# A change to a kernel

A Trainium2 kernel in raw Bass. Each change is traced through the code before it is run; then its result is given, and at the end why.

## The inputs

From the reference program:

~~~python
kernel_name = 'mk_decoder_preln_d2_seqx_r4_38a69a'
~~~

The reference program's inputs, by name, type and shape:

~~~text
x: float32 [8, 256, 256]
ctx_768: float32 [8, 256, 192]
L0_attn_Wq: float32 [4, 256, 256]
L0_attn_bq: float32 [4, 256]
L0_attn_Wk: float32 [4, 256, 256]
L0_attn_bk: float32 [4, 256]
L0_attn_Wv: float32 [4, 256, 256]
L0_attn_bv: float32 [4, 256]
L0_attn_Wo: float32 [4, 256, 256]
L0_attn_bo: float32 [4, 256]
L0_attn_W1: float32 [4, 256, 1024]
L0_attn_b1: float32 [4, 1024]
L0_attn_W2: float32 [4, 1024, 256]
L0_attn_b2: float32 [4, 256]
L0_attn_g1: float32 [4, 256]
L0_attn_be1: float32 [4, 256]
L0_attn_g2: float32 [4, 256]
L0_attn_be2: float32 [4, 256]
L0_attn_gf: float32 [256]
L0_attn_bef: float32 [256]
L0_xattn_Wv: float32 [128, 256]
L0_xattn_bv: float32 [128]
L0_xattn_Wt: float32 [128, 192]
L0_xattn_bt: float32 [128]
L0_ffn_gate_w: float32 [256, 8]
L0_ffn_w0: float32 [256, 256]
L0_ffn_b0: float32 [256]
L0_ffn_w1: float32 [256, 256]
L0_ffn_b1: float32 [256]
L1_attn_in_proj_w: float32 [1024, 256]
L1_attn_in_proj_b: float32 [1024]
L1_attn_conv_w: float32 [512, 1, 4]
L1_attn_conv_b: float32 [512]
L1_attn_x_proj_w: float32 [96, 512]
L1_attn_dt_proj_w: float32 [512, 64]
L1_attn_dt_proj_b: float32 [512]
L1_attn_out_proj_w: float32 [256, 512]
L1_attn_out_proj_b: float32 [256]
L1_attn_A_log: float32 [512, 16]
L1_attn_D: float32 [512]
L1_xattn_Wq: float32 [256, 512]
L1_xattn_Wk: float32 [192, 512]
L1_xattn_Wv: float32 [192, 512]
L1_xattn_Wo: float32 [512, 256]
L1_xattn_bo: float32 [256]
L1_ffn_Wr: float32 [256, 8]
L1_ffn_br: float32 [8]
L1_ffn_W1: float32 [8, 256, 1024]
L1_ffn_b1: float32 [8, 1024]
L1_ffn_W2: float32 [8, 1024, 256]
L1_ffn_b2: float32 [8, 256]
~~~

## The kernel

This version passes the check below. Parts that the changes do not touch are left out, as marked.

~~~python
import numpy as np
import concourse.bass as bass
from concourse import mybir
from contextlib import ExitStack
F32 = mybir.dt.float32
BF16 = mybir.dt.bfloat16
I32 = mybir.dt.int32
I16 = mybir.dt.int16
ALU = mybir.AluOpType
ACT = mybir.ActivationFunctionType
AX = mybir.AxisListType.X
P = 128
B, S, D = 8, 256, 256
N = B * S
NT = N // P
KC = D // P
PAIRS = B // 2
TT = 4
W = TT * P
L, H, HD, FF = 4, 16, 16, 1024
# ... lines 21 to 24 left out
DI, NS, DTR, KCONV = 512, 16, 64, 4
BC = 2 * NS
IC = DI // P
NG = 2
UNITS = NS // NG * IC
# ... lines 30 to 32 left out
NE, EF, CAP = 8, 1024, N * 2 // 8
SIM_EPS = 1e-8
NORM_MIN = 1e-30
DECAY_TOP = 1.0 - 2.0 ** -15
DECAY_STEPS = 2.0 ** 15
DECAY_MID = DECAY_STEPS - 0.5 - 2.0 ** -9
SCALE = QD ** -0.5
ATTN_STEPS, FFN_STEPS = 4, 12
BLOCKS, SLOTS = 6, 12
# ... lines 42 to 47 stand in the diff
HEAD = "AAAAAAVVAAVVVVVAA"
HEAD_A, HEAD_V = HEAD.count("A"), HEAD.count("V")
LATE, LATE_X = 10, 2
C_ID, C_TRI, C_STRICT, C_ONES, C_BD = 0, 128, 256, 384, 512
# ... lines 52 to 55 left out
C_ALL = C_LOWER + NE * NE
# ... lines 57 to 72 left out
class Steps:
    def __init__(self, eng, sem):
        self.eng, self.sem, self.base, self.n = eng, sem, 0, 0
# ... lines 76 to 92 left out
    def after(self, ins):
        self.passed(self.mark(ins))
    def apart(self, ins):
        self.n += 1
        ins.then_inc(self.sem, 1)
        hold(self.eng, self.sem, self.base + self.n)
def hold(eng, sem, value):
    eng.wait_ge(sem, value)
    eng.sem_inc(HELD[0], 1)
# ... lines 102 to 122 left out
        return p + 1, p, 0 if q is None else q
    return (0, 0, 0) if q is None else (PAIRS, PAIRS, q)
# ... lines 125 to 130 stand in the diff
    def __call__(self, *shape, rows=P):
        n = int(np.prod(shape))
# ... lines 133 to 136 left out
        elif len(shape) == 3:
            part = part.rearrange("p (a b c) -> p a b c", a=shape[0], b=shape[1])
        return part
def decoder(nc, t, out):
    ctx = ExitStack()
    def sem(name):
        return ctx.enter_context(nc.semaphore(name))
    ts = bass.ts
    ARENA = 51 * 1024 + 576
    arena = ctx.enter_context(nc.sbuf_tensor("arena", [P, ARENA], F32))
    keep = Arena(arena, 0)
    xst = keep(NT, D)
    hst = keep(NT, D)
    const = keep(C_ALL)
    stats, mv, ve, rstd = keep(TT, 6), keep(TT, 2), keep(TT), keep(TT)
    lgall = keep(NT, 8)
    ident, tri = const[:, C_ID:C_ID + P], const[:, C_TRI:C_TRI + P]
# ... lines 154 to 181 left out
    w_r = a(KC, NE)
# ... lines 183 to 185 left out
    conv_b, dt_b, skip = cols[:, 26:30], cols[:, 30:34], cols[:, 34:38]
    rows2 = a(4 * D + 2 * D + NE)
    r_gf, r_bef, r_out, r_xo = (rows2[:, i * D:(i + 1) * D] for i in range(4))
    r_pair, r_r = rows2[:, 4 * D:6 * D], rows2[:, 6 * D:6 * D + NE]
    acol = a(IC, NS)
# ... lines 191 to 193 left out
    uh_2, xn, xnT = a(NG, W), a(TT, D), a(KC, W)
    ctxT = a(2, W)
    STAGE = a.at
    dn = xn
    spare = hst[:, (PAIRS - 2) * TT:PAIRS * TT, :].rearrange("p t d -> p (t d)")
# ... lines 199 to 205 stand in the diff
    steps16 = [one.bitcast(I16).rearrange("p (n t) -> p n t", n=NG) for one in (dtr_bc, more)]
    dtr_bc = dtr_bc[0:DTR + BC, :]
    dtr, bc = dtr_bc[0:DTR, :], dtr_bc[DTR:DTR + BC, :]
    late = a.at
    Bs, Cs = zip(*((a(NG, W), a(NG, W)) for _ in range(2)))
# ... lines 211 to 216 stand in the diff
    xpad = arena[:, units_at:units_at + IC * 2 * (S + KCONV - 1)].rearrange("p (c s t) -> p c s t", c=IC, s=2)
    soft_e, soft_l, soft_d, soft_r = chunks_at(units_at), chunks_at(units_at + IC * W), dtx, chunks_at(late + 2 * NG * W)
    qT, kT, vv = a(QC, W), a(QC, W), a(TT, QI)
    mx, nm, sm = a(4, 2), a(4, 2), a(TT, QH)
    pexp, pT = [a(2, S) for _ in range(2)], [a(4, P) for _ in range(2)]
    at2, at2T = a(QI), a(QC, P)
    ctxN = a(W)
# ... lines 224 to 229 left out
    above, level = a(NT, NE, NE), a(NT, NE, NE)
    cnt, sel, top = a(NT, NE), a(NT, NE), [a(NT, NE) for _ in range(2)]
    picked, before, rank = a(NT, NE), a(NT, NE), a(NT, NE)
# ... lines 233 to 240 left out
    xg, xgT, gTe, ye = [a(TT, D) for _ in range(2)], a(KC, W), a(EF // P, W), [a(TT, D) for _ in range(2)]
    back = [a(NT, D) for _ in range(2)]
    assert a.at <= ARENA, a.at
    rows_to = nc.dram_tensor("rows_to_experts", (NE * CAP, D), F32, kind="Internal").ap()
    bc_rows = nc.dram_tensor("bc_rows", (BC, W), F32, kind="Internal").ap()
    rows_back = nc.dram_tensor("rows_from_experts", (NE * CAP, D), F32, kind="Internal").ap()
    pa = [ctx.enter_context(nc.psum_tensor(f"pa{i}", [P, 512], F32)) for i in range(4)]
# ... lines 248 to 261 stand in the diff
    qkv_w_in, wo_in, w1_in, w2_in = sem("qkv_w_in"), sem("wo_in"), sem("w1_in"), sem("w2_in")
    bvo_in, ln1_in, ln2_in = sem("bvo_in"), sem("ln1_in"), sem("ln2_in")
    dve_step, pool_step, act_step = sem("dve_step"), sem("pool_step"), sem("act_step")
# ... lines 265 to 283 left out
    v2_done, v2_out = sem("v2_done"), sem("v2_out")
    proj_added = sem("proj_added")
# ... lines 286 to 292 stand in the diff
    pT_done, pT_out, av2_done, at2_ready, wo2_done = (sem(n) for n in ("pT_done", "pT_out", "av2_done", "at2_ready", "wo2_done"))
    route_done, wo2_out = sem("route_done"), sem("wo2_out")
    u_ready, dtx_ready = sem("u_ready"), sem("dtx_ready")
    at2T_done, at2T_out = sem("at2T_done"), sem("at2T_out")
    xr_ready = sem("xr_ready")
    soft_e_ready, soft_u_ready, abs_ready, relu_ready = sem("soft_e_ready"), sem("soft_u_ready"), sem("abs_ready"), sem("relu_ready")
    logits_ready, sel_ready, rank_done, lt_ready, gexp_ready, places_ready = (
        sem(n) for n in ("logits_ready", "sel_ready", "rank_done", "lt_ready", "gexp_ready", "places_ready"))
# ... lines 301 to 308 left out
    GROUPS = PAIRS + 4 * L * PAIRS + PAIRS
# ... lines 310 to 315 left out
    def _(sp):
        sp.dma_start(const, t["consts"]).then_inc(const_in, 16)
        for p in range(PAIRS):
            sp.dma_start(xst[:, TT * p:TT * p + TT, :],
                         t["x"][p * W:(p + 1) * W, :].rearrange("(t p) d -> p t d", p=P)).then_inc(x_in[p], 16)
        def layer_weights(l, first):
            def after(sem, per_pair):
                if not first:
                    sp.wait_ge(sem, l * PAIRS * per_pair)
# ... lines 325 to 331 left out
            sp.dma_start(vecs[:, V_BV:V_G1, :], t["rows"][l, V_BV:V_G1].partition_broadcast(P)).then_inc(bvo_in, 16)
# ... lines 333 to 335 left out
            sp.dma_start(vecs[:, V_G1:V_B2, :], t["rows"][l, V_G1:V_B2].partition_broadcast(P)).then_inc(ln1_in, 16)
# ... lines 337 to 343 left out
            sp.dma_start(vecs[:, V_B2:, :], t["rows"][l, V_B2:].partition_broadcast(P)).then_inc(ln2_in, 16)
# ... lines 345 to 355 left out
        sp.dma_start(rows2, t["rows2"].partition_broadcast(P)).then_inc(w_in_2, 16)
# ... lines 357 to 364 left out
        def context(p, first, more, done):
            sp.dma_start(first, t["ctxT"][0:P, ts(p, W)]).then_inc(done, 16)
            sp.dma_start(more, t["ctxT"][P:CT, ts(p, W)]).then_inc(done, 16)
# ... lines 368 to 385 stand in the diff
        context(0, ctxN, ctxN_more, ctxn_in)
        for p in range(PAIRS):
# ... lines 388 to 391 left out
        def expert_weights(e, j):
# ... lines 393 to 395 left out
            sp.dma_start(b2e[j], t["L1_ffn_b2"][e].partition_broadcast(P)).then_inc(we_in[j], 16)
# ... lines 397 to 413 left out
        for p in range(PAIRS):
            sp.wait_ge(final_ready, TT * p + TT)
            sp.dma_start(out[p * W:(p + 1) * W, :].rearrange("(t p) d -> p t d", p=P), xst[:, TT * p:TT * p + TT, :]).then_inc(out_done, 16)
        sp.wait_ge(out_done, 16 * PAIRS)
    @block.gpsimd
    def _(pool):
        step = Steps(pool, pool_step)
        def deviations(n, c, k):
            hold(pool, var_ready, n)
            step.apart(nc.gpsimd.tensor_scalar(ve[:, c:c + k], mv[:, c:c + k, 1], LN_EPS, None, ALU.add))
            nc.gpsimd.tensor_tensor(rstd[:, c:c + k], ve[:, c:c + k], mhalf[:, 0:k], ALU.pow).then_inc(rstd_ready, 1)
# ... lines 425 to 429 left out
        nc.gpsimd.tensor_copy(hbuf, hst[:, 0:TT, :]).then_inc(hbuf_ready, 1)
# ... lines 431 to 435 left out
        def layer(n, attn, ffn, end, after):
# ... lines 437 to 439 left out
            if after is not None:
                hold(pool, h_ready, 2 * n + 4)
                hold(pool, ht_done, 2 * n + 2)
                nc.gpsimd.tensor_copy(hbuf, hst[:, ts(after, TT), :]).then_inc(hbuf_ready, 1)
            if ffn:
                groups = 4 * m if end is None else 4 * m + end
# ... lines 446 to 456 left out
            if attn:
# ... lines 458 to 460 left out
                nc.gpsimd.tensor_tensor(xb, hst[:, ts(p, TT), :], row(V_BO, TT), ALU.add).then_inc(xb_ready, 1)
# ... lines 462 to 470 left out
        def send_rows(first, end, places):
# ... lines 472 to 474 left out
            for i in range(first, end):
                if places == 1:
                    pool.wait_ge(av2_done, 16 * (PAIRS - 1) + i + 1)
                for k in range(2):
                    nc.gpsimd.indirect_dma_start(
                        out=rows_to, out_offset=bass.IndirectOffsetOnAxis(ap=into[k][:, i:i + 1], axis=0), in_=hst[:, i, :], in_offset=None,
                        bounds_check=NE * CAP - 1, oob_is_err=False).then_inc(scattered, 16)
        def mixer(p, q, n):
            heads, tails, ends = begun(p, q)
            groups = 3 * heads + tails + ends
# ... lines 485 to 491 stand in the diff
            if p is not None:
                deviations(GROUPS + groups + more + 1, 0, TT)
                more += 1
            if q is not None:
                deviations(GROUPS + groups + more + 1, 0, TT)
                hold(pool, xr_ready, q + 1)
                if p is None:
                    pool.sem_inc(xf_kept, 1)
# ... lines 500 to 508 stand in the diff
            for j in range(2):
                pool.wait_ge(ye_kept[j], 16 * (NE // 2 - 1 + (1 - j if k == 0 else 1)))
            pool.wait_ge(order_ready, 2)
            rows = CAP * (NE - 1 + k)
# ... lines 513 to 518 left out
    def _(act):
        def layer(n, attn, ffn, end, after):
            m = n - 1
            def input_evacuated(n, k):
                act.wait_ge(ht_done, 2 * n + k + 1)
                nc.scalar.copy(hT[:, k, :], po[k][:, :]).then_inc(ht_out, 1)
# ... lines 525 to 533 left out
            if ffn:
                for s in range(2):
                    act.wait_ge(ytr_done, 2 * m + s + 1)
                    nc.scalar.copy(yT[:, :, s * S:(s + 1) * S], pt[s][:, :].rearrange("p (k t) -> p k t", k=KC)).then_inc(ytr_out, 1)
# ... lines 538 to 541 left out
            for half in range(2):
                if ffn:
                    for i in range(FM // 2 * half, FM // 2 * (half + 1)):
                        act.wait_ge(up_done, FM * m + i + 1)
                        nc.scalar.activation(gT[:, i, :], pa[(i + 2) % 4][:, :], ACT.Gelu, bias=b1[:, i:i + 1]).then_inc(gelu_ready, 1)
                if attn and half == 0:
                    for c in range(KC):
                        act.wait_ge(den_done, 2 * n + c + 1)
                        nc.scalar.activation(rden[:, c, :], pt[c][:, :], ACT.Copy, bias=ATT_EPS).then_inc(den_out, 1)
            def scores_copied(s):
# ... lines 552 to 554 left out
                for g in range(4):
                    act.wait_ge(sc_done, 4 * (BLOCKS * n + block) + g + 1)
                    nc.scalar.copy(scm[:, (4 * block + g) % SLOTS, :, :], pa[g][:, :].rearrange("p (h q) -> p h q", h=4)).then_inc(sco_ready, 1)
# ... lines 558 to 566 left out
        a_ = nc.scalar.activation
        step = Steps(act, act_step)
        act.wait_ge(w_in_2, W2_IN)
        a_(acol, acol, ACT.Exp).then_inc(a_exp, 1)
        step.enter()
        def top_gates(first, end, ready):
            act.wait_ge(lt_ready, ready)
            a_(gexp[:, first:end], gexp[:, first:end], ACT.Exp).then_inc(gexp_ready, 1)
        def mixer(p, q, n):
# ... lines 576 to 579 left out
            def projected_square(u, full, square, bias):
                bank = part(u)
                a_(full, bank, ACT.Identity, bias=bias)
                a_(square, bank, ACT.Square, bias=bias).then_inc(head_a, 1)
            def root(u, norm):
                a_(norm, part(u)[:, 0:norm.shape[1]], ACT.Sqrt).then_inc(head_a, 1)
            def rows_out(u, s):
                nc.scalar.copy(xnT[:, :, s * S:(s + 1) * S], part(u).rearrange("p (k t) -> p k t", k=KC)).then_inc(head_a, 1)
# ... lines 588 to 595 left out
            def gate_exp():
                act.wait_ge(head_v, HEAD_V * n + 3)
                a_(lg, lg, ACT.Exp).then_inc(ge_ready, 1)
            def experts_silu():
                for i in range(TT):
                    act.wait_ge(head_v, HEAD_V * n + 4 + i)
                    a_(eb[:, i, :], eb[:, i, :], ACT.Silu).then_inc(sil_ready, 1)
# ... lines 603 to 621 left out
            def x_half(c):
                act.wait_ge(in_done, 8 * n + c + 1)
                a_(xpad[:, c, :, 3:3 + S], x_banks[c][:, :].rearrange("p (s t) -> p s t", s=2), ACT.Identity,
                   bias=in_b[:, c:c + 1]).then_inc(in_out, 1)
            def z_half(c):
                act.wait_ge(in_done, 8 * n + IC + c + 1)
                a_(zs[:, c, :], z_banks[c][:, :], ACT.Silu, bias=in_b[:, IC + c:IC + c + 1]).then_inc(in_out, 1)
            def conv_silu(c):
                act.wait_ge(conv_ready, IC * n + c + 1)
                a_(xs[:, c, :], xs[:, c, :], ACT.Silu).then_inc(xs_ready, 1)
            def late(k, dst, bank):
                act.wait_ge(late_done, LATE * tails + LATE_X * ends + k + 1)
                bank = bank[:, :]
                if len(dst.shape) == 3:
                    bank = bank.rearrange("p (k t) -> p k t", k=KC)
                nc.scalar.copy(dst, bank).then_inc(late_out, 1)
# ... lines 638 to 662 stand in the diff
                act.wait_ge(v2_done, TT * q + m + 1)
                nc.scalar.copy(vv[:, m, :], banks[m][:, :]).then_inc(v2_out, 1)
            def cross(i):
                if i % 2 == 0 and 1 <= i // 2 <= 16:
# ... lines 667 to 671 left out
                    for b in range(2):
                        last = a_(pexp[u % 2][:, b, :], at.score[u % 2][:, b * S:(b + 1) * S], ACT.Exp, bias=nm[:, u % 4, b:b + 1], scale=SCALE,
# ... lines 674 to 678 left out
                if i in VALUE_COPIES and not at.lone:
                    value_out(VALUE_COPIES.index(i), value_banks)
# ... lines 681 to 689 left out
            if p is not None:
                step.at(ACT_STEPS * p + 2)
                for i in range(UNITS):
# ... lines 693 to 699 stand in the diff
                        cross(i)
                    if n is not None:
                        head(i)
            elif n is not None:
                for i in range(UNITS):
# ... lines 705 to 709 left out
                        top_gates(0, NT - TT, 1)
# ... lines 711 to 717 stand in the diff
                cross(UNITS + 1)
            if n is not None:
                x_half(1)
                x_half(2)
                if p is not None:
                    act.wait_ge(ysum_done, UNITS * p + UNITS)
                x_half(3)
                conv_silu(0)
            if crossing:
                cross(UNITS + 3)
            if n is not None:
                conv_silu(1)
                conv_silu(2)
                if p is not None:
                    act.wait_ge(yg_ready, IC * p + IC)
# ... lines 733 to 737 left out
                for c in range(IC):
                    act.wait_ge(dtp_done, IC * n + c + 1)
                    a_(soft_e[:, c, :], dt_banks[c][:, :], ACT.Abs, bias=dt_b[:, c:c + 1]).then_inc(abs_ready, 1)
                act.wait_ge(abs_ready, IC * n + IC)
                halves = [slice(0, IC // 2), slice(IC // 2, IC)]
                for half in halves:
                    a_(soft_e[:, half], soft_e[:, half], ACT.Exp, scale=-1.0).then_inc(soft_e_ready, 1)
                z_half(2)
                z_half(3)
# ... lines 747 to 753 stand in the diff
                    a_(soft_l[:, half], soft_d[:, half], ACT.Ln).then_inc(soft_ready, 1)
            if p is not None:
                for k in range(4):
                    late(routed + k, kT[:, k, :], late_banks[k])
                for s in range(2):
# ... lines 759 to 771 stand in the diff
            for j in range(2):
                for s in range(2):
                    act.wait_ge(tr3_done, 4 * q + 2 * j + s + 1)
                    nc.scalar.copy(xgT[:, :, s * S:(s + 1) * S], pt[s][:, :].rearrange("p (k t) -> p k t", k=KC)).then_inc(tr3_out, 1)
                act.wait_ge(we_in[j], 64 * q + 64)
                for m in range(EF // P):
                    act.wait_ge(up3_done, 16 * q + 8 * j + m + 1)
                    a_(gTe[:, m, :], pa[m % 4][:, :], ACT.Gelu, bias=b1e[j][:, m:m + 1]).then_inc(gelu3_ready, 1)
    @block.vector
    def _(dve):
        step = Steps(dve, dve_step)
        v = nc.vector
        def normalise(n, c, src, dst):
            for i, one in enumerate(src):
# ... lines 786 to 797 left out
        def first_rows(p):
            step.at(p)
            at = [bass.ds(p * TT + i, 1) for i in range(TT)]
            normalise(p + 1, 0, [xst[:, j, :].rearrange("p a d -> p (a d)") for j in at],
                      [hst[:, j, :].rearrange("p a d -> p (a d)") for j in at]).then_inc(h_ready, 2)
# ... lines 803 to 810 left out
        def layer(n, attn, ffn, end, after):
# ... lines 812 to 827 left out
            def capped(j):
                dve.wait_ge(qk_done, 4 * n + j + 1)
                v.tensor_scalar(expq[:, j, :], pa[(j + 2) % 4][:, :], qkb[:, j:j + 1], 0.0, ALU.add, ALU.min).then_inc(min_ready, 1)
# ... lines 831 to 939 left out
        def compared(first, end):
            n = end - first
            lg = lgall[:, first:end, :]
            one, other = lg.unsqueeze(2).broadcast_to([P, n, NE, NE]), lg.unsqueeze(3).broadcast_to([P, n, NE, NE])
# ... lines 944 to 1011 left out
        def mixer(p, q, n):
            heads, tails, ends = begun(p, q)
            step.at(HEAD_STEPS * heads + TAIL_STEPS * tails + CROSS_STEPS * ends)
            groups = GROUPS + 3 * heads + tails + ends
# ... lines 1016 to 1020 left out
            def wide(r, n):
                return r.unsqueeze(1).broadcast_to([P, n, r.shape[1]])
# ... lines 1023 to 1047 left out
            def similar(s):
                bank = part(6 + s)
                last = v.tensor_tensor(two(dn, s), bank.rearrange("p (t d) -> p t d", t=2), two(dn, s), ALU.mult)
                last.then_inc(head_v, 1)
            def gate_logits():
                gates = part(10)[:, 0:TT * E0].rearrange("p (t e) -> p t e", t=TT)
                step.after(v.tensor_reduce(gmax, gates, AX, ALU.max))
                v.tensor_tensor(lg, gates, gmax.unsqueeze(2).broadcast_to([P, TT, E0]), ALU.subtract).then_inc(head_v, 1)
# ... lines 1056 to 1073 left out
            def head(i):
                if i == 0:
                    statistics(rows_of(n))
                if i == 1:
                    if p is not None:
                        dve.wait_ge(tail_tr, p)
                    scaled(groups + 1, rows_of(n), xnt).then_inc(xn_ready, 1)
# ... lines 1081 to 1091 left out
                if i == 9:
                    scaled(groups + 2, rows_of(n), xnt).then_inc(xn_ready, 1)
# ... lines 1094 to 1110 left out
                if i == 22:
                    scaled(groups + 3, rows_of(n), xnt).then_inc(xn_ready, 1)
            def cross(i):
# ... lines 1114 to 1118 left out
                if i % 8 == 0 and i >= 8:
# ... lines 1120 to 1122 left out
                    v.tensor_tensor(at2.rearrange("p (h d) -> p h d", h=QH), bank_av[:, :].rearrange("p (h d) -> p h d", h=QH),
                                    sm[:, tile, :].unsqueeze(2).broadcast_to([P, QH, QD]), ALU.mult).then_inc(at2_ready, 1)
                if i % 8 == 3 + drain and i >= 11 + drain:
                    tile = (i - 11 - drain) // 8
                    row_of = xst[:, bass.ds(q * TT + tile, 1), :].rearrange("p a d -> p (a d)")
                    dve.wait_ge(wo2_done, 4 * q + tile + 1)
# ... lines 1129 to 1156 stand in the diff
                for tap in range(KCONV):
                    at = KCONV - 1 - tap
                    src, w_tap = xpad[:, c, :, at:at + S], cw[:, c, at:at + 1]
# ... lines 1160 to 1166 left out
            def step_sizes():
                halves = [slice(0, IC // 2), slice(IC // 2, IC)]
                for k, half in enumerate(halves):
                    dve.wait_ge(soft_e_ready, 2 * n + k + 1)
                    v.tensor_scalar(soft_d[:, half], soft_e[:, half], 1.0, None, ALU.add).then_inc(soft_u_ready, 1)
# ... lines 1172 to 1175 left out
                dve.wait_ge(relu_ready, IC * n + IC)
                step.after(v.tensor_tensor(dt, dt, soft_e, ALU.add))
                for k, half in enumerate(halves):
                    dve.wait_ge(soft_ready, 2 * n + k + 1)
                    step.after(v.scalar_tensor_tensor(soft_l[:, half], soft_d[:, half], 1.0, soft_l[:, half], ALU.is_gt, ALU.mult))
# ... lines 1181 to 1190 stand in the diff
                elif n is not None:
                    head(i)
                elif i:
# ... lines 1194 to 1196 left out
                    if i > 1:
                        early_routing(i - 1)
# ... lines 1199 to 1208 stand in the diff
                step.after(v.memset(xpad[:, :, :, 0:3], 0.0))
                for c in range(IC):
                    convolved(c)
            if p is not None:
                rows, pair = rows_of(p), xst[:, ts(p, TT), :]
                for s in range(2):
                    half = xst[:, bass.ds(p * TT + 2 * s, 2), :]
                    dve.wait_ge(proj_done, 2 * p + s + 1)
                    v.tensor_tensor(half, proj_banks[s][:, :].rearrange("p (t d) -> p t d", t=2), half, ALU.add).then_inc(proj_added, 1)
                dve.wait_ge(proj_added, 2 * p + 2)
                v.tensor_tensor(pair, pair, wide(r_out, TT), ALU.add).then_inc(xc_ready, 1)
                hold(dve, xc_ready, p + 1)
                statistics(rows)
            if q is not None:
                cross(UNITS + 3 + drain)
# ... lines 1224 to 1231 left out
            if n is not None:
                for c in range(IC):
                    dve.wait_ge(abs_ready, IC * n + c + 1)
                    v.tensor_scalar(dt[:, c, :], dt_banks[c][:, :], dt_b[:, c:c + 1], 0.0, ALU.add, ALU.max).then_inc(relu_ready, 1)
            if q is not None:
                scaled(cross_group + 1, rows_of(q), [xr[:, i, :] for i in range(TT)]).then_inc(xr_ready, 1)
            if n is not None:
# ... lines 1239 to 1245 stand in the diff
            assert step.n == want, (step.n, want)
        ssm_and_cross(dve, mixer)
# ... lines 1248 to 1254 left out
        def experts_out(q, first):
            for j in range(2):
                dve.wait_ge(we_in[j], 64 * q + 64)
                if not first:
                    dve.wait_ge(ye_kept[j], 16 * q)
                for s in range(2):
                    dve.wait_ge(down3_done[j], 2 * q + s + 1)
                    v.tensor_tensor(two(ye[j], s), po[s][:, :].rearrange("p (t d) -> p t d", t=2),
                                    b2e[j].unsqueeze(1).broadcast_to([P, 2, D]), ALU.add).then_inc(ye_ready[j], 1)
# ... lines 1264 to 1276 left out
    def _(pe):
        mm = nc.tensor.matmul
        def transposed(dst, src):
            return nc.tensor.transpose(dst, src, ident)
# ... lines 1281 to 1439 left out
        def mixer(p, q, n):
# ... lines 1441 to 1452 left out
            def text():
                bank = part(0)
                pe.wait_ge(ctxn_in, 32 * n + 32)
                mm(bank, w_st[:, 0, :], ctxN, start=True, stop=False)
                mm(bank, w_st[DTR:P, 1, :], ctxN_more, start=False, stop=True).then_inc(head_done, 1)
            def text_norm():
                bank = part(1)
                pe.wait_ge(head_a, HEAD_A * n + 1)
                mm(bank, ones, tsq, start=True, stop=True).then_inc(head_done, 1)
            def rows_transposed(u, s, k):
                bank = part(u)
# ... lines 1464 to 1468 left out
            def visual():
                bank = part(4)
# ... lines 1471 to 1474 left out
            def visual_norm():
                bank = part(5)
# ... lines 1477 to 1480 left out
            def dots(s):
                bank = part(6 + s)
# ... lines 1483 to 1486 left out
            def gates():
                bank = part(10)
# ... lines 1489 to 1493 left out
            def expert_pair(i):
                bank = part(11 + i)
# ... lines 1496 to 1502 left out
            def head(i):
# ... lines 1504 to 1523 left out
                if i == 26:
                    pe.wait_ge(head_a, HEAD_A * n + HEAD_A)
# ... lines 1526 to 1535 stand in the diff
                if u > ahead:
                    pe.wait_ge(pexp_ready, 16 * q + u - ahead)
                if not at.lone and u >= 6 and u % 4 == 2:
                    pe.wait_ge(wo2_out, 4 * q + u // 4)
                for b in range(2):
                    last = mm(at.score[u % 2][:, b * S:(b + 1) * S], qT[ts(e, QD), 2 * j + b, ts(tile, P)],
                              kT[ts(e, QD), 2 * j + b, (tile // 2) * S:(tile // 2 + 1) * S], start=True, stop=True)
# ... lines 1543 to 1574 left out
            def keys(m):
                bank = late_bank(m)
                mm(bank, w_k[:, 0, ts(m, P)], ctxT[:, 0, :], start=True, stop=False)
                mm(bank, w_k[0:CT - P, 1, ts(m, P)], ctxT[0:CT - P, 1, :], start=False, stop=True).then_inc(late_done, 1)
            def values(m):
                bank = (lone_values if at.lone else value_banks)[m][:, :]
# ... lines 1581 to 1583 left out
                mm(bank, ctxT[0:CT - P, 1, ts(m, P)], w_v[0:CT - P, 1, :], start=False, stop=True).then_inc(v2_done, 1)
            def tail_transposed(s):
                bank = late_bank(4 + s)
# ... lines 1587 to 1591 left out
            def queries(m):
                bank = late_bank(6 + m)
# ... lines 1594 to 1605 left out
            def cross(i):
# ... lines 1607 to 1624 left out
                if i % 8 == 3 + 2 * ahead and i >= 11 + 2 * ahead:
# ... lines 1626 to 1629 left out
                    for c in range(QC):
                        last = mm(at.out[:, 0:D], at2T[:, c, :], w_o[:, c, :], start=c == 0, stop=c == QC - 1)
                    last.then_inc(wo2_done, 1)
            if p is not None:
                pe.wait_ge(soft_e_ready, 2 * p + 2)
                pe.wait_ge(relu_ready, IC * p + IC)
            for i in range(UNITS + 1):
# ... lines 1637 to 1641 left out
                    cross(i)
                if n is not None:
# ... lines 1644 to 1651 stand in the diff
                cross(UNITS + 2)
            if p is not None:
                pe.wait_ge(yg_ready, IC * p + IC)
                if n is not None:
                    pe.wait_ge(in_out, 8 * n + 1)
                for s in range(2):
                    for i in range(2):
                        for c in range(IC):
                            last = mm(proj_banks[s][:, ts(i, D)], dtx[:, c, ts(2 * s + i, P)], w_out[:, c, :], start=c == 0, stop=c == IC - 1)
                    last.then_inc(proj_done, 1)
            if q is not None:
# ... lines 1663 to 1676 stand in the diff
                    if c == 0 and p is not None:
                        pe.wait_ge(proj_added, 2 * p + 1)
                    if c == 1:
                        pe.wait_ge(in_out, 8 * n + 5)
                    if c == 3:
                        pe.wait_ge(in_out, 8 * n + 6)
                    mm(dt_banks[c][:, :], w_dt[:, ts(c, P)], dtr, start=True, stop=True).then_inc(dtp_done, 1)
# ... lines 1684 to 1687 left out
            if n is not None:
                in_half(IC + 2, z_banks[2])
                in_half(IC + 3, z_banks[3])
            def rows_routed():
                pe.wait_ge(xr_ready, q + 1)
                if n is not None:
                    pe.wait_ge(abs_ready, IC * n + IC)
                    pe.wait_ge(relu_ready, IC * n + IC)
# ... lines 1696 to 1708 stand in the diff
            if p is not None:
                pe.wait_ge(w_cross_in, CROSS_W_IN)
                pe.wait_ge(ctx_in, 32 * p + 32)
                for m in range(4):
                    if n is not None and m >= 2:
                        pe.wait_ge(in_out, 8 * n + 5 + m)
# ... lines 1715 to 1729 left out
            if n is not None:
                pe.wait_ge(in_out, 8 * n + 8)
            if p is not None:
                pe.wait_ge(late_out, late_base + LATE + (LATE_X if q is not None else 0))
# ... lines 1734 to 1811 left out
~~~

## The check

Each version is built for the chip and then run in the instruction-level simulator with its race detector on. The run must end, and the outputs must be finite and agree with the reference within bounds. A version can fail by a data race, a semaphore race, a deadlock, NaN or inf, wrong values, a read of memory that it has not written, or a refusal by the build. The simulator fills memory that was never written with NaN and refuses most reads of bytes that still belong to an earlier tile. The race detector takes semaphore waits and drains, with what follows from them, as order. Queue order serves between TensorE's matmuls and transposes, except in the row-tile case below; on another engine it does not order a compute instruction's write after an earlier compute instruction's read, whatever the distance. It also counts as data races, when nothing orders them, two engines on one PSUM bank and 32-partition quadrant, reads included; two matmuls from different row tiles of one tiling mode into one bank and quadrant; and two Pool instructions in which different Q7 cores both read or both write the same 16 partitions, the cores being counted from each operand's start partition. A wait on an engine's compute instruction covers its earlier compute instructions. Most reads of SBUF or PSUM bytes last written under another tensor's name are refused, padding included.

## Change 1, to the kernel above

~~~diff
--- before.py
+++ after.py
@@ -42,6 +42,10 @@
 END_STEPS = 5
 HEAD_STEPS, TAIL_STEPS, CROSS_STEPS = 47, 5, 22
 ACT_STEPS = 2 * UNITS
+GROUP_UNITS = 2
+UNIT_GROUPS = UNITS // GROUP_UNITS
+STATISTICS = (0, 8, 21)
+GATED = 16
 CROSS_SLOTS = 38
 ROUTED_EARLY = 43
 VALUE_COPIES = (0, 1, 6, 8)
@@ -125,6 +129,8 @@
 class CrossBanks:
     def __init__(self, lone, score, tr, out):
         self.lone, self.score, self.tr, self.rows, self.out = lone, score, tr, out[0], out[1]
+def unit_of(i):
+    return i // GROUP_UNITS % (NS // NG), i // (UNITS // 2) * 2 + i % 2
 class Arena:
     def __init__(self, tile, at):
         self.tile, self.at, self.top = tile, at, at
@@ -199,7 +205,7 @@
     tT, vT, tsq, vsq = (spare[:, i * W:(i + 1) * W] for i in range(4))
     tn = tsq
     eb = spare.rearrange("p (t d) -> p t d", t=TT)
-    xr, xrT = hst[:, (PAIRS - 1) * TT:PAIRS * TT, :], uh_2
+    xr = hst[:, (PAIRS - 1) * TT:PAIRS * TT, :]
     a = Arena(arena, STAGE)
     zs, xs, dt, dtx = a(IC, W), a(IC, W), a(IC, W), a(IC, W)
     dtr_bc, more = a(W), a(W)
@@ -211,6 +217,7 @@
     units_at = a.at
     dA, uh = [a(NG, W) for _ in range(2)], [a(NG, W) for _ in range(2)]
     dA.append(a(NG, W))
+    xrT = dA.pop()
     uh.append(uh_2)
     def chunks_at(at):
         return arena[:, at:at + IC * W].rearrange("p (c t) -> p c t", c=IC)
@@ -248,14 +255,17 @@
     pt = [ctx.enter_context(nc.psum_tensor(f"pt{i}", [P, 512], F32)) for i in range(2)]
     po = [ctx.enter_context(nc.psum_tensor(f"po{i}", [P, 512], F32)) for i in range(2)]
     bank_head, bank_score, bank_tr, bank_av = pt[0], pt[1], po[0], po[1]
-    x_banks, z_banks = (pt[0], pa[0], pa[1], pa[2]), (pa[0], pa[2], pt[0], pt[1])
+    x_banks, z_banks = (pt[0], pa[2], pa[0], pa[1]), (pa[0], pa[2], pt[0], pt[1])
+    sum_banks, state_banks = (pa[0], pa[1]), (pa[3], pa[2])
     proj_banks, xp_bank = (pa[3], pt[0]), pa[1]
     def cross_banks(p, n):
         if p is None and n is None:
             return CrossBanks(True, lone_score, lone_tr, (lone_out, lone_out))
         return CrossBanks(False, (bank_score, bank_score), (bank_tr, bank_tr), (bank_tr, bank_score))
     lone_values = (po[1], pa[2], pa[3], po[0])
-    value_banks, route_banks, route_bank = (po[1], po[1], po[0], po[0]), (pa[2], pa[3]), pa[2]
+    value_banks = (po[1], po[1], po[0], po[0])
+    def route_banks(p):
+        return (pa[2], pa[3]) if p is None else (pa[0], pa[1])
     lone_score, lone_tr, lone_out = (pt[1], pt[0]), (po[0], pa[3]), pa[2]
     dt_banks, late_banks = (pa[3], pa[0], pa[1], pa[2]), (po[0], po[1], pt[0], pt[1])
     const_in, x_in = sem("const_in"), [sem(f"x_in{p}") for p in range(PAIRS)]
@@ -286,7 +296,9 @@
     in_done, in_out, conv_ready, xs_ready, xp_done, xp_out = (
         sem(n) for n in ("in_done", "in_out", "conv_ready", "xs_ready", "xp_done", "xp_out"))
     dtp_done, soft_ready, dt_ready, bc_kept = (sem(n) for n in ("dtp_done", "soft_ready", "dt_ready", "bc_kept"))
-    rows_in, starts_ready = [sem(f"rows_in{j}") for j in range(2)], sem("starts_ready")
+    b_in, c_in = ([sem(f"{n}_in{j}") for j in range(2)] for n in ("b", "c"))
+    tops_ready = sem("tops_ready")
+    da_half, scan_half, hc_half = sem("da_half"), sem("scan_half"), sem("hc_half")
     da_ready, scan_done, hc_ready, ysum_done, yg_ready, proj_done = (
         sem(n) for n in ("da_ready", "scan_done", "hc_ready", "ysum_done", "yg_ready", "proj_done"))
     s2_done, nm_ready, pexp_ready = (sem(n) for n in ("s2_done", "nm_ready", "pexp_ready"))
@@ -368,18 +380,23 @@
         def spread_rows(p):
             if p:
                 for j in range(2):
-                    sp.wait_ge(rows_in[j], 128 * p)
+                    sp.wait_ge(b_in[j], 16 * UNIT_GROUPS // 2 * p)
+                    sp.wait_ge(c_in[j], 16 * UNIT_GROUPS // 2 * p)
             sp.wait_ge(xp_out, p + 1)
             sp.dma_start(bc_rows, bc).then_inc(bc_kept, 16)
             sp.wait_ge(bc_kept, 16 * p + 16)
-            for g in range(NS // NG):
-                if g == 1:
+            for j in range(UNIT_GROUPS):
+                g = unit_of(GROUP_UNITS * j)[0]
+                if j == 1:
                     sp.wait_ge(dtx_ready, 2 * p + 1)
-                if g >= 2:
-                    sp.wait_ge(hc_ready, UNITS * p + IC * (g - 1))
-                for first, tile in ((0, Bs[g % 2]), (NS, Cs[g % 2])):
-                    sp.dma_start(tile, bc_rows[first + g * NG:first + g * NG + NG, :].partition_broadcast(P)).then_inc(rows_in[g % 2], 16)
-                if g == 2:
+                used = UNITS * p + GROUP_UNITS * (j - 1)
+                if j >= 2:
+                    sp.wait_ge(u_ready, used)
+                sp.dma_start(Bs[j % 2], bc_rows[g * NG:g * NG + NG, :].partition_broadcast(P)).then_inc(b_in[j % 2], 16)
+                if j >= 2:
+                    sp.wait_ge(hc_ready, used)
+                sp.dma_start(Cs[j % 2], bc_rows[NS + g * NG:NS + g * NG + NG, :].partition_broadcast(P)).then_inc(c_in[j % 2], 16)
+                if j == 6:
                     if p:
                         sp.wait_ge(v2_done, TT * p)
                     context(p, ctxT[:, 0, :], ctxT[0:CT - P, 1, :], ctx_in)
@@ -485,7 +502,21 @@
             step.at(groups)
             if p is None and n is None:
                 send_rows(0, NT - TT, 1)
-            if n is not None:
+            if p is not None:
+                for i in range(UNITS):
+                    c = unit_of(i)[1]
+                    j = i // GROUP_UNITS
+                    if i in (0, GATED):
+                        hold(pool, dtx_ready, 2 * p + 1 + i // GATED)
+                    if i % GROUP_UNITS == 0:
+                        hold(pool, b_in[j % 2], 16 * (UNIT_GROUPS // 2 * p + j // 2 + 1))
+                    if i >= len(uh):
+                        hold(pool, ysum_done, UNITS * p + i - len(uh) + 1)
+                    nc.gpsimd.tensor_tensor(uh[i % len(uh)], dtx[:, c, :].unsqueeze(1).broadcast_to([P, NG, W]), Bs[j % 2], ALU.mult)\
+                        .then_inc(u_ready, 1)
+                    if n is not None and i - 1 in STATISTICS:
+                        deviations(GROUPS + groups + STATISTICS.index(i - 1) + 1, 0, TT)
+            elif n is not None:
                 for k in range(3):
                     deviations(GROUPS + groups + k + 1, 0, TT)
             more = 3 if n is not None else 0
@@ -500,9 +531,10 @@
                 else:
                     nc.gpsimd.tensor_copy(hst[:, ts(q, TT), :], xr).then_inc(xf_kept, 1)
             if n is not None:
-                hold(pool, dt_ready, 2 * n + 2)
-                for one in dA:
-                    nc.gpsimd.memset(one.rearrange("p n (s t) -> p (n s) t", s=2)[:, :, 0], 0.0).then_inc(starts_ready, 1)
+                hold(pool, bc_kept, 16 * n + 16)
+                hold(pool, relu_ready, IC * n + IC)
+                for one in steps16:
+                    nc.gpsimd.memset(one.rearrange("p n (s t) -> p (n s) t", s=2)[:, :, 0], DECAY_STEPS - 1.0).then_inc(tops_ready, 1)
         ssm_and_cross(pool, mixer)
         send_rows(NT - TT, NT, 2)
         for k in range(2):
@@ -638,25 +670,25 @@
             def past_start(tile):
                 return tile.rearrange("p n (s t) -> p (n s) t", s=2)[:, :, 1:]
             def decay_exp(i, p):
-                g, c = i // IC, i % IC
-                if i < IC:
-                    act.wait_ge(dt_ready, 2 * p + 1 + i // 2)
-                if i >= len(dA):
-                    act.wait_ge(scan_done, UNITS * p + i - len(dA) + 1)
+                g, c = unit_of(i)
+                if i in (0, GATED):
+                    act.wait_ge(dt_ready, 2 * p + 1 + i // GATED)
                 for n in range(NG):
                     last = a_(past_start(dA[i % len(dA)])[:, 2 * n:2 * n + 2, :], dt[:, c, :].rearrange("p (s t) -> p s t", s=2)[:, :, 1:],
                               ACT.Exp, scale=acol[:, c, NG * g + n:NG * g + n + 1])
                 return step.mark(last)
             def decay_steps(i, exped, p):
                 step.passed(exped)
-                if i == 0:
-                    act.wait_ge(bc_kept, 16 * p + 16)
-                if i >= 2:
-                    act.wait_ge(da_ready, UNITS * p + i - 1)
+                if i < 2:
+                    act.wait_ge(tops_ready, 2 * p + 2)
                 return step.mark(a_(past_start(steps16[i % 2]), past_start(dA[i % len(dA)]), ACT.Relu, scale=-DECAY_STEPS, bias=const[:, C_MID:C_MID + 1]))
-            def decay_value(i, stepped):
+            def decay_value(i, stepped, p):
                 step.passed(stepped)
-                a_(past_start(dA[i % len(dA)]), past_start(steps16[i % 2]), ACT.Copy, scale=-1.0 / DECAY_STEPS, bias=DECAY_TOP).then_inc(da_ready, 1)
+                for half in range(NG):
+                    if i:
+                        act.wait_ge((hc_half, hc_ready)[half], UNITS * p + i)
+                    a_(state_banks[half][:, :], steps16[i % 2][:, half, :], ACT.Copy, scale=-1.0 / DECAY_STEPS, bias=DECAY_TOP)\
+                        .then_inc((da_half, da_ready)[half], 1)
             at = cross_banks(p, n)
             drain = 2 if at.lone else 0
             def value_out(m, banks):
@@ -693,7 +725,7 @@
                     if i + 1 < UNITS:
                         exped = decay_exp(i + 1, p)
                     if i:
-                        decay_value(i, stepped)
+                        decay_value(i, stepped, p)
                     if i + 1 < UNITS:
                         stepped = decay_steps(i + 1, exped, p)
                     if q is not None:
@@ -711,7 +743,7 @@
             crossing = p is not None and q is not None
             if n is not None:
                 if p is not None:
-                    act.wait_ge(scan_done, UNITS * p + UNITS)
+                    act.wait_ge(da_ready, UNITS * p + UNITS)
                 x_half(0)
             if crossing:
                 cross(UNITS)
@@ -747,7 +779,7 @@
             routed = LATE_X if q is not None and n is not None else 0
             if routed:
                 for s in range(2):
-                    late(s, xrT[:, :, s * S:(s + 1) * S], route_banks[s])
+                    late(s, xrT[:, :, s * S:(s + 1) * S], route_banks(p)[s])
             if n is not None:
                 for k, half in enumerate(halves):
                     act.wait_ge(soft_u_ready, 2 * n + k + 1)
@@ -759,13 +791,13 @@
                     late(routed + 4 + s, xnT[:, :, s * S:(s + 1) * S], late_banks[s])
             if n is not None:
                 step.at(ACT_STEPS * n)
-                decay_value(0, decay_steps(0, decay_exp(0, n), n))
+                decay_value(0, decay_steps(0, decay_exp(0, n), n), n)
             if p is not None:
                 for k in range(4):
                     late(routed + 6 + k, qT[:, k, :], late_banks[(6 + k) % 4])
             if n is None:
                 for s in range(2):
-                    late((LATE if p is not None else 0) + s, xrT[:, :, s * S:(s + 1) * S], route_banks[s])
+                    late((LATE if p is not None else 0) + s, xrT[:, :, s * S:(s + 1) * S], route_banks(p)[s])
         ssm_and_cross(act, mixer)
         top_gates(NT - TT, NT, 2)
         with act.Fori(0, NE // 2) as q:
@@ -1129,28 +1161,33 @@
                     if tile == 0:
                         dve.wait_ge(xc_ready, q + 1)
                     v.tensor_tensor(row_of, at.out[:, 0:D], row_of, ALU.add).then_inc(wo2_out, 1)
-            def drive(i):
-                g, c = i // IC, i % IC
-                if c == 0:
-                    dve.wait_ge(rows_in[g % 2], 32 * (4 * p + g // 2 + 1))
-                if i >= len(uh):
-                    dve.wait_ge(ysum_done, UNITS * p + i - len(uh) + 1)
-                v.tensor_tensor(uh[i % len(uh)], dtx[:, c, :].unsqueeze(1).broadcast_to([P, NG, W]), Bs[g % 2], ALU.mult).then_inc(u_ready, 1)
+            def scanned(i, half):
+                dve.wait_ge((da_half, da_ready)[half], UNITS * p + i + 1)
+                bank = state_banks[half][:, :]
+                v.tensor_tensor_scan(bank, bank, uh[i % len(uh)][:, half, :], 0.0, ALU.mult, ALU.add).then_inc((scan_half, scan_done)[half], 1)
+            def read_out(i, half):
+                dve.wait_ge((scan_half, scan_done)[half], UNITS * p + i + 1)
+                v.tensor_tensor(uh[i % len(uh)][:, half, :], state_banks[half][:, :], Cs[i // GROUP_UNITS % 2][:, half, :], ALU.mult)\
+                    .then_inc((hc_half, hc_ready)[half], 1)
+            def gated(c):
+                dve.wait_ge(ysum_done, UNITS * p + (c // 2 + 1) * UNITS // 2 - 1 + c % 2)
+                step.after(v.scalar_tensor_tensor(dtx[:, c, :], xs[:, c, :], skip[:, c:c + 1], sum_banks[c % 2][:, :], ALU.mult, ALU.add))
+                v.tensor_tensor(dtx[:, c, :], dtx[:, c, :], zs[:, c, :], ALU.mult).then_inc(yg_ready, 1)
             def unit(i):
-                g, c = i // IC, i % IC
-                decay, h = dA[i % len(dA)], uh[i % len(uh)]
-                flat = "p n t -> p (n t)"
-                dve.wait_ge(da_ready, UNITS * p + i + 1)
+                j = i // GROUP_UNITS
                 dve.wait_ge(u_ready, UNITS * p + i + 1)
-                v.tensor_tensor_scan(h.rearrange(flat), decay.rearrange(flat), h.rearrange(flat), 0.0, ALU.mult, ALU.add).then_inc(scan_done, 1)
+                scanned(i, 0)
                 if q is not None and i:
                     cross(i - 1)
-                if i + 1 < UNITS:
-                    drive(i + 1)
+                if i in (GATED, GATED + 1):
+                    gated(i - GATED)
+                if i % GROUP_UNITS == 0:
+                    dve.wait_ge(c_in[j % 2], 16 * (UNIT_GROUPS // 2 * p + j // 2 + 1))
+                read_out(i, 0)
+                scanned(i, 1)
                 if n is not None:
                     head(i)
-                dve.wait_ge(scan_done, UNITS * p + i + 1)
-                v.tensor_tensor(h, h, Cs[g % 2], ALU.mult).then_inc(hc_ready, 1)
+                read_out(i, 1)
             def convolved(c):
                 dve.wait_ge(in_out, 8 * n + c + 1)
                 dst = xs[:, c, :].rearrange("p (s t) -> p s t", s=2)
@@ -1181,10 +1218,6 @@
                     v.tensor_tensor(dt[:, half], dt[:, half], soft_l[:, half], ALU.add).then_inc(dt_ready, 1)
                     dve.wait_ge(dt_ready, 2 * n + k + 1)
                     v.tensor_tensor(dtx[:, half], dt[:, half], xs[:, half], ALU.mult).then_inc(dtx_ready, 1)
-            if p is not None:
-                dve.wait_ge(dtx_ready, 2 * p + 2)
-                dve.wait_ge(starts_ready, len(dA) * (p + 1))
-                drive(0)
             for i in range(UNITS):
                 if p is not None:
                     unit(i)
@@ -1199,10 +1232,8 @@
             if q is not None:
                 cross(UNITS - 1)
             if p is not None:
-                for c in range(IC):
-                    dve.wait_ge(ysum_done, UNITS * p + UNITS - IC + c + 1)
-                    step.after(v.scalar_tensor_tensor(dtx[:, c, :], xs[:, c, :], skip[:, c:c + 1], pa[c][:, :], ALU.mult, ALU.add))
-                    v.tensor_tensor(dtx[:, c, :], dtx[:, c, :], zs[:, c, :], ALU.mult).then_inc(yg_ready, 1)
+                for c in (2, 3):
+                    gated(c)
             if q is not None:
                 cross(UNITS)
             if n is not None:
@@ -1239,7 +1270,7 @@
                 step_sizes()
             if q is not None:
                 dve.wait_ge(route_done, q + 1)
-                v.tensor_tensor(lgall[:, ts(q, TT), :], route_bank[:, 0:TT * NE].rearrange("p (t e) -> p t e", t=TT), wide(r_r, TT), ALU.add)\
+                v.tensor_tensor(lgall[:, ts(q, TT), :], route_banks(p)[0][:, 0:TT * NE].rearrange("p (t e) -> p t e", t=TT), wide(r_r, TT), ALU.add)\
                     .then_inc(logits_ready, 1)
             want = (HEAD_STEPS if n is not None else 0) + (TAIL_STEPS if p is not None else 0) + (CROSS_STEPS if q is not None else 0)
             want += ROUTED_EARLY if p is None and n is None else 0
@@ -1526,10 +1557,12 @@
                     pe.wait_ge(head_v, HEAD_V * n + HEAD_V)
                     in_half(0, x_banks[0])
             def state_sum(i):
-                g, c = i // IC, i % IC
+                first, last_unit = i % GATED < 2, i % GATED >= GATED - 2
+                if i in (GATED, GATED + 1):
+                    pe.wait_ge(yg_ready, IC * p + i - GATED + 1)
                 pe.wait_ge(hc_ready, UNITS * p + i + 1)
                 for n in range(NG):
-                    last = mm(pa[c][:, :], ident, uh[i % len(uh)][:, n, :], start=g == 0 and n == 0, stop=g == NS // NG - 1 and n == NG - 1)
+                    last = mm(sum_banks[i % 2][:, :], ident, uh[i % len(uh)][:, n, :], start=first and n == 0, stop=last_unit and n == NG - 1)
                 last.then_inc(ysum_done, 1)
             def scores2(u):
                 tile, j, e = u // 4, u % 4 // 2, u % 2
@@ -1644,8 +1677,8 @@
                     head(i)
             if n is not None:
                 for c in range(1, IC):
-                    if p is not None:
-                        pe.wait_ge(yg_ready, IC * p + c)
+                    if p is not None and c >= 2:
+                        pe.wait_ge(yg_ready, IC * p + c + 1)
                     in_half(c, x_banks[c])
             if q is not None:
                 cross(UNITS + 1)
@@ -1663,14 +1696,13 @@
                 for i in range(UNITS + 3, UNITS + 4 + 2 * ahead):
                     cross(i)
             if n is not None:
-                pe.wait_ge(in_out, 8 * n + 2)
+                pe.wait_ge(in_out, 8 * n + 3)
                 in_half(IC, z_banks[0])
-                pe.wait_ge(in_out, 8 * n + 3)
+                pe.wait_ge(in_out, 8 * n + 4)
                 for c in range(IC):
                     pe.wait_ge(xs_ready, IC * n + c + 1)
                     last = mm(xp_bank[0:DTR + BC, :], w_xp[:, c, :], xs[:, c, :], start=c == 0, stop=c == IC - 1)
                 last.then_inc(xp_done, 1)
-                pe.wait_ge(in_out, 8 * n + 4)
                 in_half(IC + 1, z_banks[1])
                 pe.wait_ge(xp_out, n + 1)
                 for c in range(IC):
@@ -1696,13 +1728,13 @@
                 for s in range(2):
                     for c in range(KC):
                         for i in range(2):
-                            last = transposed(route_banks[s][:, ts(2 * c + i, P)], xr[:, 2 * s + i, ts(c, P)])
+                            last = transposed(route_banks(p)[s][:, ts(2 * c + i, P)], xr[:, 2 * s + i, ts(c, P)])
                     last.then_inc(late_done, 1)
             def router(copied):
                 pe.wait_ge(late_out, copied)
                 for i in range(TT):
                     for c in range(KC):
-                        last = mm(route_bank[:, ts(i, NE)], xrT[:, c, ts(i, P)], w_r[:, c, :], start=c == 0, stop=c == KC - 1)
+                        last = mm(route_banks(p)[0][:, ts(i, NE)], xrT[:, c, ts(i, P)], w_r[:, c, :], start=c == 0, stop=c == KC - 1)
                 last.then_inc(route_done, 1)
             if n is not None and q is not None:
                 rows_routed()
~~~

### Trace

1. The hunks in order.
   - Constants: GROUP_UNITS = 2, UNIT_GROUPS = 16, GATED = 16. `unit_of(i)` gives g = i//2 % 8 and c = i//16*2 + i%2.
   - `xrT` moves from `uh_2` to the third dA buffer, leaving `len(dA)` at 2.
   - Banks: sums in pa[0]/pa[1], decay and state in pa[3]/pa[2]. `x_banks` is permuted and `route_banks` depends on p.
   - Semaphores: `rows_in` becomes `b_in`/`c_in`, `starts_ready` becomes `tops_ready`, and three half semaphores are added.
   - SP: B and C rows are sent per group of two units.
   - Pool: takes over the uh product (`drive`) and memsets the start columns of `steps16`.
   - ACT: the decay goes to PSUM in halves.
   - DVE: scan and read-out by halves, with `gated` split out.
   - PE: sums in two banks; waits and router banks follow.

2. Arena layout. W = 512, NG = 2, IC = 4. In floats from `units_at`: dA[0] 0–1023, dA[1] 1024–2047, uh[0] 2048–3071, uh[1] 3072–4095, xrT 4096–5119. soft_e is `chunks_at(units_at)`, 0–2047. soft_l is `chunks_at(units_at + IC * W)`, 2048–4095, so soft_l[:, 0:2] is uh[0] and soft_l[:, 2:4] is uh[1]. xpad has 4·2·259 = 2072 floats and reaches 24 floats into uh[0]. xrT lies clear of all three. No space is added.

3. Start columns. `steps16` holds 1024 int16 per partition; memset writes 32767 at t = 0 of each sequence. The copy gives -32767/32768 + (1 - 1/32768) = 0, the required reset. Could memset destroy dtr or bc while they are read? Pool holds `bc_kept, 16 * n + 16` (the DMA read) and `relu_ready, IC * n + IC`, which DVE reaches after abs_ready and therefore after dtp_done. The previous pair's ACT reads of both buffers precede abs_ready. ACT waits `tops_ready, 2 * p + 2` at i < 2. This closes.

4. ACT reuse of dA and steps16. At i = 1, decay_exp(2) overwrites dA[0], read by decay_steps(0). decay_value(0) passed that mark, so it closes. decay_steps(2) then overwrites steps16[0], read by decay_value(0). decay_value(1) first waits `hc_ready >= 32p + 1`; that read-out follows the scan which waited da_ready for unit 0. The same holds at i = 16 and for decay_steps(31). decay_exp(0) waits dt_ready 2p+1, after DVE's `dt + soft_e`, so all soft_e reads are over.

5. PSUM state. decay_value(i) writes pa[3] after hc_half reaches 32p+i, and pa[2] after hc_ready reaches 32p+i. DVE scans pa[3] after da_half and pa[2] after da_ready. Each bank therefore has one engine at a time. The scan and the read-out each have one PSUM and one SBUF tensor input and fp32 output, which fits the Trainium skill's PSUM page (at most one VectorE tensor input from PSUM, 4-byte writes).

6. Sums. Even units use pa[0], odd pa[1]. c = 0 ends at unit 14; gated(0) waits ysum_done 32p+15, and gated(1) waits 32p+16. state_sum(16) waits yg_ready 4p+1 before restarting pa[0]. gated(2) waits 32p+31, gated(3) 32p+32. Unit 16's wait on u_ready 32p+17 covers Pool's reads of dtx chunk 0 before gated(0) overwrites it. This closes.

7. Row DMAs. b_in[0] counts j = 0, 2, ..., 14: eight DMAs, 128 per pair. Pool's first wait is 16·(8p+1), at j = 14 it is 16·(8p+8). Bs[j%2] is rewritten after u_ready 32p+2(j-1), covering group j-2. Cs waits the same count on hc_ready. At j = 2, u_ready 32p+2 needs only group 0, so no cycle forms. One DMA is in flight per semaphore, since each refill follows consumption of the earlier one.

8. Pool's product, first trips. The old DVE code waited `dve.wait_ge(dtx_ready, 2 * p + 2)` before drive(0), that is, both halves of the step sizes. This block is removed. The new code reads `if i in (0, GATED): hold(pool, dtx_ready, 2 * p + 1 + i // GATED)`. At p = 0, i = 0 it waits dtx_ready 1 and b_in[0] 16, then writes uh[0] = soft_l[:, 0:2]. That half's last read is DVE's dt add for k = 0, before dtx_ready 1. Unit 0 is safe.

9. At i = 1, i is neither 0 nor 16, i % 2 is 1, and i < `len(uh)` = 3. No wait precedes the write of uh[1], floats 3072–4095, which is soft_l[:, 2:4]. Is DVE finished with that half? step_sizes runs `for k, half in enumerate(halves)`: dtx_ready 1 is raised at the end of k = 0. Only then does k = 1 execute `scalar_tensor_tensor(soft_l[:, half], soft_d[:, half], 1.0, soft_l[:, half], ...)`, and then `v.tensor_tensor(dt[:, half], dt[:, half], soft_l[:, half], ALU.add)`. Both touch uh[1], one writing and one reading.

10. Does another Pool wait cover k = 1? b_in[0]'s first DMA depends on bc_kept, which follows xp_out and precedes step_sizes. relu_ready 4 precedes the k loop. The statistics call comes after the product at i = 1. dtx_ready 2p+2 is next held at i = 16, and the first ysum_done hold is at i = 3. The bodies of `Steps.at` and `ssm_and_cross` are left out; the printed waits supply no edge. ACT's Ln into soft_l[:, 2:4] also has no edge to Pool's write at i = 1. The accesses are unordered for every pair, pair 0 included.

11. Remaining places. decay_value(0) writes pa[3] and pa[2] after the relu reads of dt_banks, covered by dt_ready. With p present the router uses pa[0]/pa[1]; DVE's logits read precedes its next read-outs, and PE waits hc_ready before restarting pa[0]. in_half(1) writes pa[2] after state_sum(31) waited hc_ready 32p+32. in_half(2) waits yg_ready 4p+3 and in_half(3) 4p+4, matching pa[0] and pa[1].

12. Weighing. The arithmetic, bank hand-over and counts close. One fault remains, and it depends on no particular schedule: Pool's unit 1 writes uh[1] after only dtx_ready 2p+1, while DVE's second half of step_sizes still writes and reads the same bytes as soft_l. It arises at the first pair, before any output exists, so the race detector should meet it first. Corrupted dt values would be only a consequence. The forecast is a data race in SBUF.

Verdict before the run: it fails with a data race (chance of passing: 7 in 100).

### Result

The version failed with a data race.

~~~text
RaceCondition: Single-core race (core 0)
WRITE(arena) without proper synchronization with prior op WRITE(arena) which is DVE instruction #1428, but this WRITE is only synchronized with DVE instructions through #1427.
Prior Instruction I-6447 : DVE TensorScalarPtr wait:S[soft_ready]>=2 out=[dt.float32@arena_set+33783:[[52800, 128], [1, 1024]]] in=[dt.float32@arena_set+24567:[[52800, 128], [1, 1024]], 1, dt.float32@arena_set+33783:[[52800, 128], [1, 1024]]] op0=AluOpType.is_gt reverse0=False op1=AluOpType.mult reverse1=False apply_transpose=False is_tensor_scalar_addr=False is_scalar_tensor_tensor=True is_tensor_tensor_scan=False negate_second_output=False  update:S[dve_step]++1
Current Instruction I-1051 :  PL TensorTensor out=[dt.float32@arena_set+33783:[[52800, 128], [1, 1024]]] in=[dt.float32@arena_set+24055:[[52800, 128], [0, 2], [1, 512]], dt.float32@arena_set+26615:[[52800, 128], [1, 1024]]] op=AluOpType.mult  update:S[u_ready]++1
~~~

## Trying a fix

Step 9 found this fault. The current write is Pool's product for unit 1 (input dtx chunk 1 at 24055, output uh[1] at 33783). The prior write is DVE's k = 1 `scalar_tensor_tensor` on soft_l[:, 2:4], also at 33783; Pool needs dtx_ready 2p+2 there.

~~~diff
--- before.py
+++ after.py
@@ -507,6 +507,6 @@
                     c = unit_of(i)[1]
                     j = i // GROUP_UNITS
-                    if i in (0, GATED):
-                        hold(pool, dtx_ready, 2 * p + 1 + i // GATED)
+                    if i in (0, 1):
+                        hold(pool, dtx_ready, 2 * p + 1 + i)
                     if i % GROUP_UNITS == 0:
                         hold(pool, b_in[j % 2], 16 * (UNIT_GROUPS // 2 * p + j // 2 + 1))
~~~

The second hold moves from unit 16 to unit 1. Count 2p+2 is raised by DVE's last product of `step_sizes`, after its accesses to soft_l[:, 2:4] and its wait for ACT's second Ln. It also covers the dtx chunks read from unit 16 on. The number of holds stays equal, and step_sizes waits on no product of that pair, so no cycle forms. The remaining risk is a second fault that this early race hid, perhaps at a left-out line. Chance of passing: 80 in 100.

The patched version passed the check.

The run confirms that holding `dtx_ready` 2p+2 at unit 1 closes the race and that no second fault appears in the simulator; the patched version was not run on a chip. It cures the fault. It keeps Pool's products 1 and 2 from overlapping the second half of `step_sizes`. Product 1 had to be kept off it, while product 2 writes `uh_2` and in the last pair waits only because it stands behind product 1. Products 3 to 15 never overlapped it, since the `ysum_done` hold at unit 3 needs DVE's read-out of unit 0, which DVE issues after `step_sizes`. Rotating `uh` so that unit 1 takes `uh_2` would let the hold move to unit 2; that was not tried.

## Why change 1 failed

The deciding rule, from the Trainium skill's architecture page, is that engines run independently and synchronise only through semaphores. Before the change DVE issued the product itself, after `dve.wait_ge(dtx_ready, 2 * p + 2)`, so its own step sizes were over. A chip could add products into `dt`, or have `soft_l` values overwrite unit 1's product. Whether timing lets it happen there is not run.

The trace in hindsight. Steps 8 to 10 decided it, and their deciding points hold: the removed wait, the overlap, and no Pool hold up to the write at i = 1 that covers the k = 1 half. One detail of step 10 is wrong: it says that `bc_kept` precedes `step_sizes`, but both only follow `xp_out`, and no printed wait orders one before the other. Either way `b_in` gives Pool no edge from the k = 1 half. Step 10 left `Steps.at` and `ssm_and_cross` open; the reported synchronisation through #1427 settles that they add no such edge. The patched version's pass supports the closures of steps 3 to 7 in the simulator only.

To carry over. When work moves from one engine to another and its opening wait is split, check every rotated buffer it writes, not only its input, against scratch views of the same bytes and the semaphore count at which their last use ends.
